# A change to a kernel

A Trainium2 kernel in raw Bass. Each change is traced through the code before it is run; then its result is given, and at the end why.

## The inputs

The reference program's inputs, by name, type and shape:

~~~text
x: float32 [8, 128, 512]
ctx_4096: float32 [8, 128, 512]
pos_BxS2: int32 [8, 128]
mask_BxSxS2_bk0: bool [8, 128, 128]
mask_Bx1x4096_ff1: float32 [8, 1, 512]
mask_BxSxS2_ik0: int32 [8, 128, 128]
L0_xattn_position_bias: float32 [32, 128, 128]
L0_xattn_ln_weight: float32 [512]
L0_xattn_w_q: float32 [4096, 512]
L0_xattn_w_k: float32 [4096, 512]
L0_xattn_w_v: float32 [4096, 512]
L0_xattn_w_out: float32 [512, 4096]
L0_ffn_W_base: float32 [512, 512]
L0_ffn_b_base: float32 [512]
L0_ffn_W_router: float32 [8, 512]
L0_ffn_b_router: float32 [8]
L0_ffn_lora_A: float32 [8, 512, 16]
L0_ffn_lora_B: float32 [8, 16, 512]
L1_xattn_Wq: float32 [64, 128]
L1_xattn_bq: float32 [64]
L1_xattn_Wk: float32 [64, 128]
L1_xattn_bk: float32 [64]
L1_xattn_Wv: float32 [64, 128]
L1_xattn_bv: float32 [64]
L1_xattn_Wo: float32 [128, 64]
L1_xattn_bo: float32 [128]
L1_ffn_weight: int8 [512, 512]
L1_ffn_weight_scales: float16 [512]
L1_ffn_bias: float16 [1, 512]
L2_xattn_Wq: float32 [512, 4096]
L2_xattn_Wk: float32 [512, 1024]
L2_xattn_Wv: float32 [512, 1024]
L2_xattn_Wo: float32 [4096, 512]
L2_ffn_w1: float32 [1376, 512]
L2_ffn_w2: float32 [1376, 512]
L2_ffn_w3: float32 [512, 1376]
L3_xattn_Wq: float32 [512, 4096]
L3_xattn_Wk: float32 [512, 1024]
L3_xattn_Wv: float32 [512, 1024]
L3_xattn_Wo: float32 [4096, 512]
L3_xattn_q_norm_w: float32 [128]
L3_xattn_k_norm_w: float32 [128]
L3_ffn_A_w: float32 [512, 512]
L3_ffn_B_w: float32 [512, 512]
L3_ffn_Wq_w: float32 [16, 512]
L3_ffn_keys: float32 [64, 16]
~~~

## The kernel

This version passes the check below. Parts that the changes do not touch are left out, as marked.

~~~python
import math
from contextlib import ExitStack
import numpy as np
import concourse.bass as bass
from concourse import mybir
F32 = mybir.dt.float32
F32R = mybir.dt.float32r
BF16 = mybir.dt.bfloat16
F16 = mybir.dt.float16
I32 = mybir.dt.int32
I8 = mybir.dt.int8
U8 = mybir.dt.uint8
# ... lines 13 to 19 left out
NT = NB * P
BANK = 512
H = 32
# ... lines 23 to 32 left out
class Steps:
    def __init__(self, engine, sem, base=0):
        self.engine, self.sem, self.base, self.n = engine, sem, base, 0
    def mark(self, ins):
        ins.then_inc(self.sem, 1)
        self.n += 1
    def wait(self):
        self.engine.wait_ge(self.sem, self.base + self.n)
class Stage:
    def __init__(self, nc, name):
        self.nc, self.name, self.ctx, self.sems = nc, name, ExitStack(), []
    def sem(self, name):
        s = self.nc.alloc_semaphore(name=f"{self.name}_{name}")
        self.sems.append(s)
        return s
# ... lines 48 to 59 left out
class Norm:
    def __init__(self, st, space):
# ... lines 62 to 64 left out
        self.var, self.rstd, self.half = space[:, 8, :], space[:, 9, :], space[:, 10, :]
        self.var_ready, self.rstd_ready = st.sem("var_ready"), st.sem("rstd_ready")
        self.half_set = st.sem("half_set")
# ... lines 68 to 84 left out
class TransposedNorm:
    def __init__(self, nc, st, x, ident, h_t, banks, space, h, lnw_in=None, h2=None, sq=None):
        self.nc, self.x, self.ident, self.h_t, self.lnw_in, self.h, self.h2, self.sq = nc, x, ident, h_t, lnw_in, h, h2, sq
        self.tp = [bank.rearrange("p (c n) -> p c n", c=DC) for bank in banks]
        self.norm = Norm(st, space)
        self.rms = lnw_in is not None
        self.src = h2 if self.rms else h
        self.h_ready, self.tp_ready, self.hi_done, self.lo_done, self.own = (
            st.sem(n) for n in ("h_ready", "tp_ready", "hi_done", "lo_done", "norm_own"))
        if self.rms:
            self.ssq, self.ms, self.r2, self.lnw = (space[:, (i + 11) * NB:(i + 11) * NB + n]
                                                    for i, n in enumerate((NB, NB, NB, DC)))
            self.lnw_loaded, self.ssq_ready, self.ms_ready, self.r2_ready, self.ln_ready = (
                st.sem(n) for n in ("lnw_loaded", "ssq_ready", "rms_ready", "r2_ready", "ln_ready"))
# ... lines 99 to 142 left out
    def on_tensor(self, pe):
        for b in range(NB):
# ... lines 145 to 147 left out
            for c in range(DC):
                ins = self.nc.tensor.transpose(self.tp[b % 4][:, c, :], self.src[:, b, c * P:(c + 1) * P], self.ident[:, :])
            ins.then_inc(self.tp_ready, 1)
        pe.wait_ge(self.lo_done, NB)
    def on_scalar(self, act):
# ... lines 153 to 161 left out
        for b in range(NB):
# ... lines 163 to 165 left out
            if self.rms:
                for c in range(DC):
                    ins = nc.scalar.activation(dst[:, c, :], tile[:, c, :], ACT.Copy, scale=self.lnw[:, c:c + 1])
            else:
                ins = nc.scalar.activation(dst, tile, ACT.Copy)
# ... lines 171 to 179 left out
class Rounding:
    SCALE = 2.0 ** 60
    def __init__(self, nc, st, at, flat_in, rounded, first, sizes):
# ... lines 183 to 190 left out
        cols = blocks * NF4_BLOCK
        self.w = at("nf_w", [P, 2, cols])
        self.t = at("nf_t", [P, NF4_RING, cols], BF16)
        self.acc = at("nf_acc", [P, 2, cols])
# ... lines 195 to 197 left out
        self.loaded = [st.sem("nf_loaded0"), st.sem("nf_loaded1")]
        self.stored = [st.sem("nf_stored0"), st.sem("nf_stored1")]
        self.shifts_set, self.own, self.v_ready, self.t_ready, self.t_used, self.done = (
            st.sem(n) for n in ("nf_shifts_set", "nf_own", "nf_v_ready", "nf_t_ready", "nf_t_used", "nf_done"))
# ... lines 202 to 215 left out
    def on_scalar(self, act, count):
        for unit in range(self.act_at, min(self.act_at + count, len(self.sizes) * NF4_UNITS)):
# ... lines 218 to 232 left out
            cols = slice(0, self.width(p))
            self.nc.scalar.activation(self.t[:, m % NF4_RING, cols], self.w[:, p % 2, cols], ACT.Identity,
                                      bias=self.shifts[:, u - 2:u - 1], scale=self.SCALE).then_inc(self.t_ready, 1)
        self.act_at += count
    def on_vector(self, dve, count):
        nc = self.nc
        for unit in range(self.dve_at, min(self.dve_at + count, len(self.sizes) * NF4_UNITS)):
            p, u = unit // NF4_UNITS, unit % NF4_UNITS
            cols, blocks = slice(0, self.width(p)), self.sizes[p]
            w, acc = self.w[:, p % 2, cols], self.acc[:, p % 2, cols]
# ... lines 243 to 264 left out
            else:
# ... lines 266 to 268 left out
                c, t = self.terms[i][1], self.t[:, m % NF4_RING, cols]
# ... lines 270 to 312 left out
def bias_attention_stage(nc, x, ident, ctx_t, h_t, free_at, x_in, ident_in, ctxt_in, pieces_in, mask_in, bias_in, lnw_in,
                         nf4):
    st = Stage(nc, "a0")
    KB = 1024
# ... lines 317 to 351 left out
    raw_loaded = [st.sem(f"raw_loaded{n}") for n in range(4)]
    ctx_loaded = [st.sem(f"ctx_loaded{n}") for n in range(DC)]
    bias_loaded = [st.sem("bias_loaded0"), st.sem("bias_loaded1")]
    (x_loaded, ident_loaded, lnw_loaded, mask_loaded, ctx_hi, ctx_lo, split_own, split_done, a_ready, kept, added, bias_ready,
     neg_set, s_ready, s_used, shift_ready, exp_done, inv_ready, norm_done, t_ready, pt_done, o_ready, o_hi, o_taken, own,
     own_norm, ln_ready, ssq_ready, ms_ready, r2_ready, h_ready, hp_ready, h_hi, h_lo) = (st.sem(n) for n in (
         "x_loaded ident_loaded lnw_loaded mask_loaded ctx_hi ctx_lo split_own split_done a_ready kept added bias_ready "
         "neg_set s_ready s_used shift_ready exp_done inv_ready norm_done t_ready pt_done o_ready o_hi o_taken own "
         "own_norm ln_ready ssq_ready ms_ready r2_ready h_ready hp_ready h_hi h_lo").split())
    weights, tiles = bias_weights(), bias_tiles()
    split_count = counted(weights)
    made_count = counted(tiles)
    kept_count = counted([key for key in tiles if key[0] != "o"])
    added_count = counted([key for key in tiles if key[0] == "o"])
    def bank(key):
        return pa[:, (made_count[key] - 1) % BIAS_RING, :]
    with nc.Block() as block:
# ... lines 369 to 390 left out
        def _(pool):
            def split(key):
                n = split_count[key] - 1
                kind, i = key
                src = raw[:, n % 4, :]
                if kind in "kq":
                    dst = wqk[:, "qk".index(kind)]
                    if i > 0:
                        pool.wait_ge(a_ready, made_count[kind, i - 1, 1])
                elif kind == "v":
                    dst = wv[:, :, :, i % 4, :]
                    if i >= 4:
                        pool.wait_ge(a_ready, made_count["v", i // 4 - 1, NB - 1])
                else:
                    dst = wo[:, i % 2]
                    pool.wait_ge(a_ready, made_count["o", i // 2 - 1, NB - 1] if i >= 2 else made_count["q", 0, 0])
                if kind != "o":
                    src = src.rearrange("p (c n) -> p c n", c=DC)
                pool.wait_ge(raw_loaded[n % 4], 16 * (n // 4 + 1))
                nc.gpsimd.tensor_scalar(dst[:, HI], src, 1.0, 0.0, ALU.mult, ALU.add).then_inc(split_own, 1)
                pool.wait_ge(split_own, n + 1)
                nc.gpsimd.tensor_tensor(dst[:, LO], src, dst[:, HI].bitcast(F32), ALU.subtract).then_inc(split_done, 1)
# ... lines 413 to 464 left out
        def _(pe):
            def tile_of(key):
                n = made_count[key] - 1
# ... lines 468 to 473 left out
                return bank(key)
# ... lines 475 to 482 left out
            def turn(kind, n):
                src = h_t if kind == "q" else ctx_t
                pe.wait_ge(split_done, split_count[kind, n])
                for half in range(2):
                    out = tile_of((kind, n, half))
                    for c in range(DC):
                        ins = mm3(nc, out, lambda p: wqk[:, "qk".index(kind), p, c, :],
                                  lambda p: src[:, p, c, half * BANK:(half + 1) * BANK], c == 0, c == DC - 1)
                    ins.then_inc(a_ready, 1)
            def transpose_h(b):
                pe.wait_ge(h_ready, b + 1)
                if b >= 4:
                    pe.wait_ge(h_lo, b - 3)
# ... lines 496 to 498 left out
            def scores(head, t):
# ... lines 500 to 502 left out
                for i in range(4):
                    cols = slice((4 * t + i) * P, (4 * t + i + 1) * P)
                    ins = nc.tensor.matmul(pscore[:, t, i * P:(i + 1) * P], qt[:, cols], kt[:, cols], start=True, stop=True)
# ... lines 506 to 513 left out
            def weigh(head, t):
                pe.wait_ge(pt_done, 2 * head + t + 1)
                cols = slice(head % 4 * P, (head % 4 + 1) * P)
                for i in range(4):
                    ins = nc.tensor.matmul(ptv[:, t, i * P:(i + 1) * P], v[:, head // 4 % 2, 4 * t + i, cols],
# ... lines 519 to 532 left out
            pe.wait_ge(h_lo, NB)
# ... lines 534 to 562 left out
        def _(act):
            def keep(key):
                kind, n, i = key
                dst = v[:, n % 2, i, :] if kind == "v" else (qt if kind == "q" else kt)[:, i * BANK:(i + 1) * BANK]
                act.wait_ge(a_ready, made_count[key])
                nc.scalar.activation(dst, bank(key), ACT.Copy).then_inc(kept, 1)
# ... lines 569 to 574 left out
            for c in range(DC):
                act.wait_ge(ctx_loaded[c], 16)
                nc.scalar.activation(ctx_t[:, HI, c, :], ctx_raw[:, c, :], ACT.Copy).then_inc(ctx_hi, 1)
# ... lines 578 to 591 left out
            for b in range(NB):
                act.wait_ge(hp_ready, b + 1)
                nc.scalar.activation(h_t[:, HI, :, b * P:(b + 1) * P], ph[b % 4], ACT.Copy).then_inc(h_hi, 1)
# ... lines 595 to 602 left out
            for h in range(H):
                for t in range(2):
                    act.wait_ge(t_ready, 2 * h + t + 1)
                    nc.scalar.activation(pt[:, t, :], ptv[:, t, :], ACT.Copy).then_inc(pt_done, 1)
# ... lines 607 to 612 left out
                if h % 2 == 0 and h > 0:
                    act.wait_ge(a_ready, made_count["o", h // 2 - 1, NB - 1])
                for t in range(2):
                    act.wait_ge(o_ready, 2 * h + t + 1)
                    nc.scalar.activation(ot[:, h % 2, HI, t * BANK:(t + 1) * BANK], ptv[:, t, :], ACT.Copy).then_inc(o_hi, 1)
# ... lines 618 to 627 left out
        def _(dve):
            steps = Steps(dve, own)
            def rest_of_h(b):
                dve.wait_ge(h_hi, b + 1)
                dst = h_t[:, :, :, b * P:(b + 1) * P]
                nc.vector.tensor_tensor(dst[:, LO], ph[b % 4], dst[:, HI].bitcast(F32), ALU.subtract).then_inc(h_lo, 1)
# ... lines 634 to 650 left out
            def rest_of_o(head, t):
                dve.wait_ge(o_hi, 2 * head + t + 1)
                cols = slice(t * BANK, (t + 1) * BANK)
                nc.vector.tensor_tensor(ot[:, head % 2, LO, cols], ptv[:, t, :], ot[:, head % 2, HI, cols].bitcast(F32),
                                        ALU.subtract).then_inc(o_taken, 1)
            def add_output(n, b):
                key = ("o", n, b)
                dve.wait_ge(a_ready, made_count[key])
                if n > 0:
                    dve.wait_ge(added, added_count["o", n - 1, b])
                nc.vector.tensor_tensor(x[:, b, :], bank(key), x[:, b, :], ALU.add).then_inc(added, 1)
# ... lines 662 to 666 left out
            norm.stats_on_vector(nc, Steps(dve, own_norm), x)
# ... lines 668 to 740 left out
def latent_attention_stage(nc, x, ident, ctx_t, h_t, free_at, pieces_in, kq_norm_in):
    st = Stage(nc, "a3")
    KB = 1024
# ... lines 744 to 764 left out
    top, shift, total, inv, qms, qsc, half = (next_at(n, [P, NB]) for n in (
        "top", "shift", "total", "inv", "qms", "qsc", "half"))
# ... lines 767 to 774 left out
    raw_loaded = [st.sem(f"raw_loaded{n}") for n in range(4)]
    (kqw_loaded, const_set, kw_ready, split_own, split_done, a_ready, kv_copied, kept, q_hi, kt_hi, taken, squared, ss_ready, qsc_ready,
     ks_own, ks_ready, krs_ready, kn_ready, s_ready, shift_ready, exp_done, inv_ready, norm_done, t_ready, pt_done,
     o_ready, o_hi, o_taken, own, own_norm, h_ready, hp_ready, h_hi, h_lo) = (st.sem(n) for n in (
         "kqw_loaded const_set kw_ready split_own split_done a_ready kv_copied kept q_hi kt_hi taken squared ss_ready qsc_ready "
         "ks_own ks_ready krs_ready kn_ready s_ready shift_ready exp_done inv_ready norm_done t_ready pt_done "
         "o_ready o_hi o_taken own own_norm h_ready hp_ready h_hi h_lo").split())
    weights, tiles = latent_weights(), latent_tiles()
    split_count = counted(weights)
    made_count = counted(tiles)
# ... lines 785 to 788 left out
    def bank(key):
        return pa[:, (made_count[key] - 1) % LATENT_RING, :]
    def blocks(part, i):
        return 4 * (part % 2) + 2 * i, part // 2
    with nc.Block() as block:
# ... lines 794 to 803 left out
        def _(pool):
            def split(key):
                n = split_count[key] - 1
                kind, i = key
                src = raw[:, n % 4, :]
                if kind == "q":
                    dst = wq
                    if i > 0:
                        pool.wait_ge(a_ready, made_count["q", i - 1, 1])
                elif kind in "kv":
                    dst = wkv[:, :, :, "kv".index(kind), :]
                    if i > 0:
                        pool.wait_ge(a_ready, made_count["kv", i - 1, 3, 1])
                else:
                    dst = wo[:, i % 2]
                    if i >= 2:
                        pool.wait_ge(a_ready, made_count["o", i // 2 - 1, NB - 1])
                if kind != "o":
                    src = src.rearrange("p (c n) -> p c n", c=DC)
                pool.wait_ge(raw_loaded[n % 4], 16 * (n // 4 + 1))
                nc.gpsimd.tensor_scalar(dst[:, HI], src, 1.0, 0.0, ALU.mult, ALU.add).then_inc(split_own, 1)
                pool.wait_ge(split_own, n + 1)
                nc.gpsimd.tensor_tensor(dst[:, LO], src, dst[:, HI].bitcast(F32), ALU.subtract).then_inc(split_done, 1)
# ... lines 827 to 876 left out
        def _(pe):
            def tile_of(key):
                n = made_count[key] - 1
# ... lines 880 to 885 left out
                return bank(key)
            def keys_and_values(n, part, i):
# ... lines 888 to 890 left out
                src = (ctx_t, h_t)[s]
                pe.wait_ge(split_done, split_count["v", n])
                for m in range(2):
                    b = first + m
                    for c in range(DC):
                        ins = mm3(nc, out[:, m * 2 * P:(m + 1) * 2 * P], lambda p: src[:, p, c, b * P:(b + 1) * P],
# ... lines 897 to 918 left out
            def transpose_h(b):
                pe.wait_ge(h_ready, b + 1)
                if b >= 4:
                    pe.wait_ge(h_lo, b - 3)
# ... lines 923 to 966 left out
            pe.wait_ge(h_lo, NB)
# ... lines 968 to 1023 left out
        def _(act):
            def copy_keys(n, part, i):
                key, m = ("kv", n, part, i), 4 * n + part
                act.wait_ge(a_ready, made_count[key])
                src = bank(key).rearrange("p (b w n) -> p b w n", b=2, w=2)
                if kept_count[key] >= 3:
                    act.wait_ge(ks_own, kept_count[key] - 2)
                nc.scalar.activation(k2[:, i, :, :], src[:, :, 0, :], ACT.Square)
                nc.scalar.activation(kn[:, m % 2, 2 * i:2 * i + 2, :], src[:, :, 0, :], ACT.Copy).then_inc(kv_copied, 1)
            def keep_values(n, part, i):
                first, s = blocks(part, i)
                key = ("kv", n, part, i)
                src = bank(key).rearrange("p (b w n) -> p b w n", b=2, w=2)
                nc.scalar.activation(v[:, n % 2, first:first + 2, s, :], src[:, :, 1, :], ACT.Copy).then_inc(kept, 1)
            def queries_hi(head, half):
                key, cols = ("q", head, half), slice(half * BANK, (half + 1) * BANK)
                act.wait_ge(a_ready, made_count[key])
                nc.scalar.activation(q2[:, cols], bank(key), ACT.Square).then_inc(squared, 1)
                nc.scalar.activation(qt[:, HI, cols], bank(key), ACT.Copy).then_inc(q_hi, 1)
            def keys_hi(n, part):
                first, s = blocks(part, 0)
                key = ("kt", n, part)
                act.wait_ge(a_ready, made_count[key])
                nc.scalar.activation(kt[:, n % 2, HI, first:first + 4, s, :], bank(key).rearrange("p (b n) -> p b n", b=4),
                                     ACT.Copy, scale=kw[:, :]).then_inc(kt_hi, 1)
# ... lines 1049 to 1055 left out
            def copy_weights(head, t):
                act.wait_ge(t_ready, 4 * head + t + 1)
                nc.scalar.activation(pt[:, t, :], ptv[:, t % 2, :], ACT.Copy).then_inc(pt_done, 1)
# ... lines 1059 to 1065 left out
            for b in range(NB):
                act.wait_ge(hp_ready, b + 1)
                nc.scalar.activation(h_t[:, HI, :, b * P:(b + 1) * P], ph[b % 4], ACT.Copy).then_inc(h_hi, 1)
            keys_hi(0, 0)
            for part in range(2, 4):
                act.wait_ge(a_ready, made_count["kt", 0, part - 2])
# ... lines 1072 to 1085 left out
            for h in range(H):
# ... lines 1087 to 1104 left out
                if h % 2 == 0 and h > 0:
                    act.wait_ge(a_ready, made_count["o", h // 2 - 1, NB - 1])
                for t in range(2):
                    act.wait_ge(o_ready, 2 * h + t + 1)
                    nc.scalar.activation(ot[:, h % 2, HI, t * BANK:(t + 1) * BANK], ptv[:, t, :], ACT.Copy).then_inc(o_hi, 1)
# ... lines 1110 to 1114 left out
        def _(dve):
            steps, key_steps = Steps(dve, own), Steps(dve, ks_own)
            def rest_of_h(b):
                dve.wait_ge(h_hi, b + 1)
                dst = h_t[:, :, :, b * P:(b + 1) * P]
                nc.vector.tensor_tensor(dst[:, LO], ph[b % 4], dst[:, HI].bitcast(F32), ALU.subtract).then_inc(h_lo, 1)
# ... lines 1121 to 1133 left out
            def rest_of_keys(n, part):
# ... lines 1135 to 1138 left out
                nc.vector.scalar_tensor_tensor(dst[:, LO], bank(key).rearrange("p (b n) -> p b n", b=4), kw[:, :],
                                               dst[:, HI].bitcast(F32), ALU.mult, ALU.subtract).then_inc(taken, 1)
            def rest_of_queries(head, half):
                key, cols = ("q", head, half), slice(half * BANK, (half + 1) * BANK)
                dve.wait_ge(q_hi, q_count[key])
                nc.vector.tensor_tensor(qt[:, LO, cols], bank(key), qt[:, HI, cols].bitcast(F32), ALU.subtract
                                        ).then_inc(taken, 1)
            def mean_squares(head):
                key = ("ss", head)
                dve.wait_ge(a_ready, made_count[key])
                nc.vector.tensor_scalar(qms[:, :], bank(key)[:, 0:NB], P * 1e-6, None, ALU.add).then_inc(ss_ready, 1)
# ... lines 1150 to 1163 left out
            def rest_of_o(head, t):
                dve.wait_ge(o_hi, 2 * head + t + 1)
                cols = slice(t * BANK, (t + 1) * BANK)
                nc.vector.tensor_tensor(ot[:, head % 2, LO, cols], ptv[:, t, :], ot[:, head % 2, HI, cols].bitcast(F32),
                                        ALU.subtract).then_inc(o_taken, 1)
            def add_output(n, b):
                key = ("o", n, b)
                dve.wait_ge(a_ready, made_count[key])
                if n > 0:
                    dve.wait_ge(taken, taken_count["o", n - 1, b])
                nc.vector.tensor_tensor(x[:, b, :], bank(key), x[:, b, :], ALU.add).then_inc(taken, 1)
            dve.wait_ge(const_set, 2)
            norm.stats_on_vector(nc, Steps(dve, own_norm), x)
# ... lines 1177 to 1256 left out
    return [(h // 2 - 1, b) for b in range(4, NB)] if h else []
def rope_tiles():
    def halves(kind, *heads):
        return [(kind, n, half) for n in heads for half in range(2)]
    order = [("v", 0, b) for b in range(NB)] + halves("r", 0, 1) + halves("k", 0, 1, 2, 3)
    order += [("v", 1, b) for b in range(NB)] + halves("k", 4, 5, 6) + halves("q", 0) + halves("k", 7) + halves("q", 1)
    for h in range(H + 1):
        order += halves("q", h + 2) if h + 2 < H else []
        order += [("o", *key) for key in rope_outputs(h)]
    return order
def rope_attention_stage(nc, x, ident, ctx_t, h_t, where, pieces_in, mask_in, pos_in, iota_in, tables_in, nf4):
    st = Stage(nc, "a2")
    KB = 1024
    def at(offset, name, shape, dt=F32):
        return nc.alloc_sbuf_tensor_at(f"a2_{name}", shape, dt, offset=offset)
    ctx_at, ht_at, free_at = where
    kt_at, v_at, wv_at = free_at, free_at + 32 * KB, free_at + 96 * KB
    kt = at(kt_at, "kt", [P, 8, NT])
    v = at(v_at, "v", [P, NB, 8 * P])
    cos = at(free_at + 64 * KB, "cos", [P, NT])
    sin = at(free_at + 68 * KB, "sin", [P, NT])
    rot = at(free_at + 72 * KB, "rot", [P, 2, 2, BANK])
    raw = at(free_at + 80 * KB, "raw", [P, 4, D])
    wqk = at(free_at + 88 * KB, "wqk", [P, 2, 2, DC, P], F32R)
    pos_i = at(kt_at, "pos_i", [P, NT], I32)
    pos = at(kt_at + 4 * KB, "pos", [P, NT])
    below = at(kt_at + 8 * KB, "below", [P, NT])
    mask = at(kt_at + 12 * KB, "mask", [P, NB, P], I32)
    hn = at(kt_at + 16 * KB, "hn", [P, NB, D])
    hot = at(ht_at, "hot", [P, DC, NT], F32R)
    pair = at(ht_at + 16 * KB, "pair", [P, 2, DC, 2, P], F32R)
    tab = at(ht_at + 24 * KB, "tab", [P, DC, 2, P])
    wv = at(wv_at, "wv", [P, 2, DC, 4, P], F32R)
    qt = at(wv_at, "qt", [P, NT])
    wo = at(wv_at + 4 * KB, "wo", [P, 3, 2, D], F32R)
    ot = at(ctx_at, "ot", [P, 3, 2, NT], F32R)
    prob = at(ctx_at + 24 * KB, "prob", [P, NB, P])
    pt = at(ctx_at + 28 * KB, "pt", [P, 2, BANK])
    place = [free_at + 112 * KB]
    def next_at(name, shape, dt=F32):
        size = int(np.prod(shape[1:])) * (2 if dt == BF16 else 4)
        place[0] += -(-size // 32) * 32
        return at(place[0] - -(-size // 32) * 32, name, shape, dt)
    neg = next_at("neg", [P, NB, P], BF16)
    ident_bf = next_at("ident_bf", [P, P], BF16)
    top, shift, total, inv = (next_at(n, [P, NB]) for n in ("top", "shift", "total", "inv"))
    space = next_at("space", [P, 11 * NB])
    iota = next_at("iota", [P, DC])
    rounding = Rounding(nc, st, next_at, *nf4)
    pa = st.ps("pa", [P, ROPE_RING, BANK])
    pscore = st.ps("pscore", [P, 2, BANK])
    ptv = st.ps("ptv", [P, 2, BANK])
    ph = [t[:, n, :].rearrange("p (c n) -> p c n", c=DC) for t in (pscore, ptv) for n in range(2)]
    norm = Norm(st, space)
# ... lines 1311 to 1320 stand in the diff
    taken_count = counted([key for key in tiles if key[0] != "v"])
    kept_count = counted([key for key in tiles if key[0] == "v"])
    sum_count = counted([key for key in tiles if key[0] in "kq"])
    turned = [key for key in weights if key[0] in "kq"]
    def bank(key):
        return pa[:, (made_count[key] - 1) % ROPE_RING, :]
    def side(step):
        return (2, 1, 2) if step < 14 else (2, 0, 2)
    with nc.Block() as block:
        @block.sync
        def _(sp):
            for n, key in enumerate(weights):
                if n >= 4:
                    sp.wait_ge(split_done, n - 3)
                sp.dma_start(raw[:, n % 4, :], pieces_in[n, :, :]).then_inc(raw_loaded[n % 4], 16)
                if n == 3:
                    sp.dma_start(pos_i[:, :], pos_in.rearrange("(o b) t -> o (b t)", o=1).broadcast_to([P, NT])
                                 ).then_inc(tab_loaded, 16)
                    sp.dma_start(iota[:, :], iota_in).then_inc(tab_loaded, 16)
                    for w in range(2):
                        sp.dma_start(tab[:, :, w, :], tables_in[w].rearrange("(c p) d -> p c d", p=P)
                                     ).then_inc(tab_loaded, 16)
                    sp.dma_start(mask[:, :, :], mask_in.rearrange("b q k -> q b k")).then_inc(mask_loaded, 16)
        @block.gpsimd
        def _(pool):
            def split(key):
                n = split_count[key] - 1
                kind, i = key
                src = raw[:, n % 4, :]
                if kind in "kq":
                    m = turned.index(key)
                    dst = wqk[:, m % 2]
                    if m >= 2:
                        pool.wait_ge(a_ready, made_count[(*turned[m - 2], 1)])
                elif kind == "v":
                    dst = wv[:, :, :, i % 4, :]
                    if i >= 4:
                        pool.wait_ge(a_ready, made_count["v", 0, NB - 1])
                else:
                    dst = wo[:, i % 3]
                    if i >= 3:
                        pool.wait_ge(a_ready, made_count["o", (i - 3) // 2, NB - 1])
                    else:
                        pool.wait_ge(a_ready, made_count["v", 1, NB - 1])
                if kind != "o":
                    src = src.rearrange("p (c n) -> p c n", c=DC)
                pool.wait_ge(raw_loaded[n % 4], 16 * (n // 4 + 1))
                nc.gpsimd.tensor_scalar(dst[:, HI], src, 1.0, 0.0, ALU.mult, ALU.add).then_inc(split_own, 1)
                pool.wait_ge(split_own, n + 1)
                nc.gpsimd.tensor_tensor(dst[:, LO], src, dst[:, HI].bitcast(F32), ALU.subtract).then_inc(split_done, 1)
            def add_turned(kind, n, half):
                cols = slice(half * BANK, (half + 1) * BANK)
                dst = qt[:, cols] if kind == "q" else kt[:, n, cols]
                slot = (sum_count[kind, n, half] - 1) % 2
                pool.wait_ge(a_taken, taken_count[kind, n, half])
                nc.gpsimd.tensor_tensor(dst, rot[:, slot, 0, :], rot[:, slot, 1, :], ALU.add).then_inc(sum_done, 1)
# ... lines 1377 to 1388 left out
            nc.gpsimd.tensor_scalar(ident_bf[:, :], ident[:, :], 1.0, 0.0, ALU.mult, ALU.add).then_inc(mask_set, 1)
            pool.wait_ge(mask_loaded, 16)
            nc.gpsimd.tensor_scalar(neg[:, :, :], mask[:, :, :], 0.0, NEG, ALU.is_equal, ALU.mult).then_inc(mask_set, 1)
            pool.wait_ge(mask_set, 2)
# ... lines 1393 to 1425 left out
        def _(pe):
            def tile_of(key):
                n = made_count[key] - 1
                if n >= ROPE_RING:
# ... lines 1430 to 1432 left out
                    else:
                        pe.wait_ge(a_taken, taken_count[last])
                return bank(key)
# ... lines 1436 to 1443 left out
            def turn(kind, n, half):
                src = h_t if kind == "q" else ctx_t
# ... lines 1446 to 1448 left out
                for c in range(DC):
                    ins = mm3(nc, out, lambda p: wqk[:, slot, p, c, :],
                              lambda p: src[:, p, c, half * BANK:(half + 1) * BANK], c == 0, c == DC - 1)
# ... lines 1452 to 1459 left out
            def transpose_h(b):
                pe.wait_ge(h_ready, b + 1)
                if b >= 4:
                    pe.wait_ge(h_lo, b - 3)
# ... lines 1464 to 1466 left out
            def scores(head, t):
                if t == 0:
                    pe.wait_ge(sum_done, sum_count["q", head, 1])
# ... lines 1470 to 1473 left out
                for i in range(4):
                    cols = slice((4 * t + i) * P, (4 * t + i + 1) * P)
                    ins = nc.tensor.matmul(pscore[:, t, i * P:(i + 1) * P], qt[:, cols], kt[:, head // 4, cols],
# ... lines 1477 to 1497 left out
                              i == 0, i == 1)
                ins.then_inc(a_ready, 1)
            values(0)
            pe.wait_ge(pair_ready, 1)
            pe.wait_ge(hot_ready, DC)
            for w in range(2):
                table(w, 0)
                table(w, 1)
            for b in range(4):
                transpose_h(b)
            for half in range(2):
                turn("k", 0, half)
            for b in range(4, NB):
                transpose_h(b)
            for n in range(1, 4):
                turn("k", n, 0)
                turn("k", n, 1)
            values(1)
            for n in range(4, 7):
                turn("k", n, 0)
                turn("k", n, 1)
            pe.wait_ge(h_lo, NB)
            turn("q", 0, 0)
            turn("q", 0, 1)
            turn("k", 7, 0)
            turn("k", 7, 1)
            pe.wait_ge(mask_set, 2)
            scores(0, 0)
            scores(0, 1)
            turn("q", 1, 0)
            turn("q", 1, 1)
            pe.wait_ge(v_kept, 2 * NB)
            for h in range(H):
                transpose_weights(h, 0)
                transpose_weights(h, 1)
                if h + 1 < H:
                    scores(h + 1, 0)
                    scores(h + 1, 1)
                if h + 2 < H:
                    turn("q", h + 2, 0)
                weigh(h, 0)
                weigh(h, 1)
                if h + 2 < H:
                    turn("q", h + 2, 1)
                if h % 2:
                    pe.wait_ge(split_done, split_count["o", h])
                    pe.wait_ge(o_taken, 2 * h + 2)
                for key in rope_outputs(h):
                    output(*key)
            for key in rope_outputs(H):
                output(*key)
        @block.scalar
        def _(act):
            def keep_values(quad, b):
# ... lines 1552 to 1557 stand in the diff
                    b = 4 * t + i
                    ins = nc.scalar.activation(prob[:, b, :], pscore[:, t, i * P:(i + 1) * P], ACT.Exp,
                                               bias=shift[:, b:b + 1], accum_out=total[:, b:b + 1])
                ins.then_inc(exp_done, 1)
            for b in range(NB):
                keep_values(0, b)
            act.wait_ge(rounding.shifts_set, 15)
            rounding.load(act, 0)
            rounding.load(act, 1)
# ... lines 1567 to 1577 stand in the diff
                    act.wait_ge(t_ready, 2 * h + t + 1)
# ... lines 1579 to 1584 stand in the diff
                    act.wait_ge(o_ready, 2 * h + t + 1)
# ... lines 1586 to 1591 stand in the diff
        @block.vector
        def _(dve):
            def keep_table(w, half):
                key = ("r", w, half)
                dve.wait_ge(a_ready, made_count[key])
                nc.vector.tensor_scalar((cos, sin)[w][:, half * BANK:(half + 1) * BANK], bank(key), ROOT_SCALE, None,
                                        ALU.mult).then_inc(a_taken, 1)
            def rest_of_h(b):
                dve.wait_ge(h_hi, b + 1)
                dst = h_t[:, :, :, b * P:(b + 1) * P]
                nc.vector.tensor_tensor(dst[:, LO], ph[b % 4], dst[:, HI].bitcast(F32), ALU.subtract).then_inc(h_lo, 1)
            def rotate(kind, n, half):
                key, cols = (kind, n, half), slice(half * BANK, (half + 1) * BANK)
                src, m = bank(key), sum_count[key] - 1
                dve.wait_ge(a_ready, made_count[key])
                if m >= 2:
# ... lines 1608 to 1617 stand in the diff
                dve.wait_ge(s_ready, 2 * head + t + 1)
                steps.mark(nc.vector.reduce_max(top[:, bs], pscore[:, t, :].rearrange("p (b k) -> p b k", k=P), AX.X))
                steps.wait()
                nc.vector.tensor_scalar(shift[:, bs], top[:, bs], -1.0, None, ALU.mult).then_inc(shift_ready, 1)
            def inverse(head, t):
                bs = slice(4 * t, 4 * t + 4)
                dve.wait_ge(exp_done, 2 * head + t + 1)
                nc.vector.reciprocal(inv[:, bs], total[:, bs]).then_inc(inv_ready, 1)
            def rest_of_o(head, t):
                dve.wait_ge(o_hi, 2 * head + t + 1)
                cols = slice(t * BANK, (t + 1) * BANK)
                nc.vector.tensor_tensor(ot[:, head % 3, LO, cols], ptv[:, t, :], ot[:, head % 3, HI, cols].bitcast(F32),
                                        ALU.subtract).then_inc(o_taken, 1)
            def add_output(n, b):
                key = ("o", n, b)
                dve.wait_ge(a_ready, made_count[key])
                if n > 0:
                    dve.wait_ge(a_taken, taken_count["o", n - 1, b])
                nc.vector.tensor_tensor(x[:, b, :], bank(key), x[:, b, :], ALU.add).then_inc(a_taken, 1)
            norm.stats_on_vector(nc, Steps(dve, own_norm), x)
            dve.wait_ge(tab_loaded, 64)
            steps.mark(nc.vector.tensor_scalar(below[:, :], pos_i[:, :], 0.0, float(MAX_POS), ALU.is_lt, ALU.mult))
            steps.mark(nc.vector.tensor_copy(pos[:, :], pos_i[:, :]))
            steps.wait()
            steps.mark(nc.vector.tensor_tensor(pos[:, :], pos[:, :], below[:, :], ALU.add))
            steps.wait()
            steps.mark(nc.vector.tensor_scalar(pos[:, :], pos[:, :], 0.0, MAX_POS - 1.0, ALU.max, ALU.min))
            steps.mark(nc.vector.tensor_copy(pair[:, HI, :, :, :], tab[:, :, :, :]))
            steps.wait()
            nc.vector.tensor_tensor(pair[:, LO, :, :, :], tab[:, :, :, :], pair[:, HI, :, :, :].bitcast(F32),
                                    ALU.subtract).then_inc(pair_ready, 1)
            for c in range(DC):
                nc.vector.tensor_scalar(hot[:, c, :], pos[:, :], iota[:, c:c + 1], None, ALU.is_equal).then_inc(hot_ready, 1)
            dve.wait_ge(norm.rstd_ready, 1)
            for b in range(NB):
                norm.apply(nc, b, hn[:, b, :], x).then_inc(h_ready, 1)
            for w in range(2):
                keep_table(w, 0)
                keep_table(w, 1)
            for b in range(4):
                rest_of_h(b)
            rotate("k", 0, 0)
            rotate("k", 0, 1)
            for b in range(4, NB):
                rest_of_h(b)
            for n in range(1, 4):
                rotate("k", n, 0)
                rotate("k", n, 1)
            rounding.on_vector(dve, 3 * NB)
            for key in (("k", 4), ("k", 5), ("k", 6), ("q", 0), ("k", 7)):
                rotate(*key, 0)
                rotate(*key, 1)
            shifts(0, 0)
# ... lines 1671 to 1697 left out
            dve.wait_ge(a_taken, taken_count["o", H // 2 - 1, NB - 1])
    st.close()
E0, R0 = 8, 16
def ffn0_stage(nc, x, ident, h_t, base_in, side_in, lora_b_in, b_base_in, b_router_in, ctx_t, ctx_kept):
    st = Stage(nc, "f0")
# ... lines 1703 to 1724 left out
    (loaded, loaded_side, side_split, base_split, side_ready, side_used, own, gate_ready, tr_ready, tr_hi, tr_lo,
     out_ready, out_used, ranked, ctx_stored) = (st.sem(n) for n in (
# ... lines 1727 to 1730 left out
    with nc.Block() as block:
# ... lines 1732 to 1781 left out
        def _(act):
            norm.on_scalar(act)
            for t in range(2):
                act.wait_ge(tr_ready, t + 1)
                nc.scalar.activation(gated[:, HI, 4 * t:4 * t + 4, :].rearrange("p b n -> p (b n)"), p_tr[:, t, :],
                                     ACT.Copy).then_inc(tr_hi, 1)
# ... lines 1788 to 1854 left out
def norm_natural_stage(nc, name, x, h):
    st = Stage(nc, name)
    norm = Norm(st, st.sb("space", [P, 11 * NB]))
    own, done = st.sem("own"), st.sem("done")
# ... lines 1859 to 1871 left out
def patch_attention_stage(nc, x, h, ident, ctx_in, mask_in, wqk_in, wv_in, wo_in, bqk_in, flag_in, bv_in, bo_in):
    st = Stage(nc, "a1")
# ... lines 1874 to 1909 left out
    (w_loaded, w_split, own, split_hi, split, pj_ready, pj_used, q_hi, k_ready, kd_hi, kd_lo, v_ready, vp_hi, vp_ready,
     mask_ready, sc_ready, sc_used, e_ready, exp_done, tr_ready, tr_hi, tr_used, pv_ready, o_ready, o_seen, ot_ready,
     ot_copied, g_ready, g_hi, g_lo, y_ready, y_used, x_done, zeros_set, pool_own, kd_part, mask_seen) = (st.sem(n) for n in names)
    loaded = [st.sem("loaded0"), st.sem("loaded1")]
    mask_again = [st.sem("mask_again0"), st.sem("mask_again1")]
# ... lines 1915 to 1917 left out
    def wait(engine, sem, value):
        if not (isinstance(value, int) and value <= 0):
            engine.wait_ge(sem, value)
# ... lines 1921 to 1932 left out
    with nc.Block() as block:
        @block.sync
        def _(sp):
# ... lines 1936 to 1943 left out
            def load_mask(b, slot, sem):
                sp.dma_start(mask[:, slot, :], mask_in[bass.ds(b, 1), :].broadcast_to([P, D])).then_inc(sem, 16)
# ... lines 1946 to 2085 left out
        def _(act):
            def split_his(b, slot):
                wait(act, pj_ready, b * PJ)
                nc.scalar.activation(hp[:, HI, :], h[:, bass.ds(b, 1), :].rearrange("p o n -> p (o n)"),
                                     ACT.Copy).then_inc(split_hi, 1)
                nc.scalar.activation(cp[:, HI, :], ctx[:, slot, :], ACT.Copy).then_inc(split_hi, 1)
# ... lines 2092 to 2095 left out
            def keys_hi(n, pslot, bslot, s, b):
                act.wait_ge(k_ready, b + 1)
                wait(act, sc_ready, n * 2 - 2)
                for i in range(4):
                    ins = nc.scalar.activation(kd[rows(i), pslot, HI, :, i, :], k32[rows(i), bslot, :, s * P:(s + 1) * P],
                                               ACT.Copy)
                ins.then_inc(kd_hi, 1)
            def values_hi(b, slot):
                act.wait_ge(v_ready, b + 1)
                nc.scalar.activation(vp[:, slot, HI, :, :, 0:DH].rearrange("p s h d -> p (s h) d"),
                                     v32[:, :, :].rearrange("p s (h d) -> p (s h) d", d=DH), ACT.Copy).then_inc(vp_hi, 1)
# ... lines 2107 to 2110 left out
            def weights_hi(n):
                for t in range(2):
                    act.wait_ge(tr_ready, n * 2 + (t + 1))
                    nc.scalar.activation(ep[:, HI, t, :, :].rearrange("p i j -> p (i j)"), ptr[:, t, :], ACT.Copy).then_inc(tr_hi, 1)
            def patch(b, slot, s, has1, has2):
# ... lines 2116 to 2127 left out
                if s == 3:
# ... lines 2129 to 2132 left out
                    nc.scalar.activation(o_all[:, bass.ds(b, 1), :].rearrange("p o n -> p (o n)"), pot[0:DK, :],
                                         ACT.Copy).then_inc(ot_copied, 1)
# ... lines 2135 to 2158 left out
            for b in range(NB):
# ... lines 2160 to 2163 left out
                nc.scalar.activation(gp[:, b % 2, HI, :], o_all[:, b, :], ACT.Copy).then_inc(g_hi, 1)
        @block.vector
        def _(dve):
# ... lines 2167 to 2177 left out
            def split_los(b, slot):
                for i, (dst, src) in enumerate(((hp, h[:, bass.ds(b, 1), :].rearrange("p o n -> p (o n)")), (cp, ctx[:, slot, :]))):
                    dve.wait_ge(split_hi, b * 2 + (i + 1))
                    nc.vector.tensor_tensor(dst[:, LO, :], src, dst[:, HI, :].bitcast(F32), ALU.subtract).then_inc(split, 1)
# ... lines 2182 to 2271 left out
def ffn1_stage(nc, x, h, ident_bf, weight_in, scales_in, bias_in):
    st = Stage(nc, "f1")
# ... lines 2274 to 2287 left out
    (loaded, w_ready, own, q_ready, tp_ready, qt_ready, acc_ready, y_ready, x_done) = (st.sem(n) for n in (
        "loaded", "w_ready", "own", "q_ready", "tp_ready", "qt_ready", "acc_ready", "y_ready", "x_done"))
    with nc.Block() as block:
# ... lines 2291 to 2296 left out
        def _(act):
            act.wait_ge(loaded, 48)
            nc.scalar.activation(w[:, :, :], words[:, :, :].bitcast(I8), ACT.Copy).then_inc(w_ready, 1)
            for b in range(NB):
# ... lines 2301 to 2303 left out
                nc.scalar.activation(qt[:, b % 2, :, :].rearrange("p c t -> p (c t)"), tp[:, b % 2, 0:D],
                                     ACT.Copy).then_inc(qt_ready, 1)
# ... lines 2306 to 2353 left out
def ffn2_stage(nc, x, ident, h_t, rounded, ctx_t, ctx_kept):
    st = Stage(nc, "f2")
# ... lines 2356 to 2359 left out
    cols = st.sb("cols", [P, 2, DC, P])
# ... lines 2361 to 2368 left out
    loaded = [st.sem("loaded0"), st.sem("loaded1")]
    (ctx_loaded, tr_ready, tr_hi, tr_used, g_ready, silu_done, a_done, g_used, a_hi, a_lo, d_ready, d_used, own) = (
        st.sem(n) for n in ("ctx_loaded", "tr_ready", "tr_hi", "tr_used", "g_ready", "silu_done", "a_done", "g_used",
# ... lines 2372 to 2375 left out
    with nc.Block() as block:
        @block.sync
        def _(sp):
            def load(start, slot):
                sp.dma_start(rows[:, slot, 0, :], w1[bass.ds(start, P), :]).then_inc(loaded[slot], 16)
                sp.dma_start(rows[:, slot, 1, :], w2[bass.ds(start, P), :]).then_inc(loaded[slot], 16)
                sp.dma_start(cols[:, slot, :, :], w3[:, bass.ds(start, P)].rearrange("(c p) h -> p c h", p=P)
# ... lines 2383 to 2394 left out
        def _(pe):
# ... lines 2396 to 2405 left out
            for n, start in turns:
                pe.wait_ge(loaded[n % 2], (n // 2 + 1) * 48)
                for which in range(3):
# ... lines 2409 to 2411 left out
                    for c in range(DC):
                        src = rows[:, n % 2, which, c * P:(c + 1) * P] if which < 2 else cols[:, n % 2, c, :]
                        ins = nc.tensor.transpose(ptr[:, k % 2, c * P:(c + 1) * P], src, ident[:, :])
# ... lines 2415 to 2433 left out
        def _(act):
            norm.on_scalar(act)
            for n, start in turns:
                for which in range(3):
# ... lines 2438 to 2443 left out
                    nc.scalar.activation(tr_dst(n, which, HI), ptr[:, k % 2, :], ACT.Copy).then_inc(tr_hi, 1)
                for half in range(2):
# ... lines 2446 to 2453 left out
                    nc.scalar.activation(a[:, n % 2, HI, half * BANK:(half + 1) * BANK], a32[:, half, :],
                                         ACT.Copy).then_inc(a_hi, 1)
# ... lines 2456 to 2496 left out
def ffn3_stage(nc, x, ident, h_t, a_in, b_in, router_in, keys_in):
    st = Stage(nc, "f3")
# ... lines 2499 to 2520 left out
    (small_loaded, a_loaded, b_loaded, own, small_split, a_split, b_split, q_ready, q_hi, q_lo, s_ready, shift_ready,
     exp_done, z_ready, z_used, tr_ready, tr_hi, tr_used, o_ready, x_done) = (st.sem(n) for n in (
# ... lines 2523 to 2526 left out
    with nc.Block() as block:
# ... lines 2528 to 2587 left out
        def _(act):
            norm.on_scalar(act)
            for half in range(2):
                act.wait_ge(q_ready, half + 1)
                nc.scalar.activation(q[:, HI, half * BANK:(half + 1) * BANK], pq[0:RD3, :], ACT.Copy).then_inc(q_hi, 1)
# ... lines 2593 to 2595 left out
            for b in range(NB):
# ... lines 2597 to 2599 left out
                nc.scalar.activation(zt[:, b % 2, HI, :, :].rearrange("p c t -> p (c t)"), ptr[:, b % 2, :],
                                     ACT.Copy).then_inc(tr_hi, 1)
        @block.vector
        def _(dve):
# ... lines 2604 to 2612 left out
            for half in range(2):
                dve.wait_ge(q_hi, half + 1)
                cols = slice(half * BANK, (half + 1) * BANK)
                nc.vector.tensor_tensor(q[:, LO, cols], pq[0:RD3, :], q[:, HI, cols].bitcast(F32), ALU.subtract).then_inc(q_lo, 1)
# ... lines 2617 to 2666 left out
def store_stage(nc, x, out):
    st = Stage(nc, "store")
    stored = st.sem("stored")
# ... lines 2670 to 2678 left out
    for kind, n in order:
# ... lines 2680 to 2684 left out
def rope_tables():
    inv_freq = (1.0 / np.float32(10000.0) ** (np.arange(0, P, 2, dtype=np.float32) / np.float32(P))).astype(np.float32)
    freqs = np.arange(MAX_POS, dtype=np.float32)[:, None] * inv_freq[None, :]
    both = np.concatenate([freqs, freqs], axis=1)
    sin = np.sin(both)
    sin[:, :P // 2] *= -1
    return np.stack([np.cos(both), sin]).astype(np.float32)
def program(nc, ins, out):
# ... lines 2693 to 2695 left out
    with ExitStack() as ctx:
# ... lines 2697 to 2704 left out
        with nc.sbuf_tensor("h_t0", [P, 2, DC, NT], F32R) as h_t:
# ... lines 2706 to 2709 left out
        with nc.sbuf_tensor("h_nat", [P, NB, D], F32) as h:
# ... lines 2711 to 2714 left out
            with nc.sbuf_tensor("ident_bf", [P, P], BF16) as ident_bf:
                made = Stage(nc, "ib")
                done = made.sem("done")
# ... lines 2718 to 2724 left out
        with nc.sbuf_tensor("h_t1", [P, 2, DC, NT], F32R) as h_t:
# ... lines 2726 to 2774 left out
~~~

## The check

Each version is built for the chip and then run in the instruction-level simulator with its race detector on. The run must end, and the outputs must be finite and agree with the reference within bounds. A version can fail by a data race, a semaphore race, a deadlock, NaN or inf, wrong values, a read of memory that it has not written, or a refusal by the build. The simulator fills memory that was never written with NaN and refuses most reads of bytes that still belong to an earlier tile.

## Change 1, to the kernel above

~~~diff
--- before.py
+++ after.py
@@ -1311,10 +1311,10 @@
     raw_loaded = [st.sem(f"raw_loaded{n}") for n in range(4)]
     (split_own, split_done, a_ready, a_taken, v_kept, sum_done, s_ready, shift_ready, exp_done, inv_ready, norm_done,
      t_ready, pt_done, o_ready, o_hi, o_taken, own, tab_loaded, mask_loaded, pair_ready, hot_ready, h_ready, hp_ready,
-     h_hi, h_lo, mask_set, own_norm) = (st.sem(n) for n in (
+     h_hi, h_lo, mask_set, own_norm, swapped) = (st.sem(n) for n in (
          "split_own split_done a_ready a_taken v_kept sum_done s_ready shift_ready exp_done inv_ready norm_done "
          "t_ready pt_done o_ready o_hi o_taken own tab_loaded mask_loaded pair_ready hot_ready h_ready hp_ready "
-         "h_hi h_lo mask_set own_norm").split())
+         "h_hi h_lo mask_set own_norm swapped").split())
     weights, tiles = rope_weights(), rope_tiles()
     split_count = counted(weights)
     made_count = counted(tiles)
@@ -1552,6 +1552,13 @@
                 key = ("v", quad, b)
                 act.wait_ge(a_ready, made_count[key])
                 nc.scalar.activation(v[:, b, quad * BANK:(quad + 1) * BANK], bank(key), ACT.Copy).then_inc(v_kept, 1)
+            def swap_halves(kind, n, half):
+                src, m = bank((kind, n, half)), sum_count[kind, n, half] - 1
+                act.wait_ge(a_ready, made_count[kind, n, half])
+                if m >= 2:
+                    act.wait_ge(sum_done, m - 1)
+                nc.scalar.activation(rot[0:64, m % 2, 1, :], src[64:128, :], ACT.Copy)
+                nc.scalar.activation(rot[64:128, m % 2, 1, :], src[0:64, :], ACT.Copy).then_inc(swapped, 1)
             def exps(head, t):
                 act.wait_ge(shift_ready, 2 * head + t + 1)
                 for i in range(4):
@@ -1567,11 +1574,22 @@
             for b in range(NB):
                 act.wait_ge(hp_ready, b + 1)
                 nc.scalar.activation(h_t[:, HI, :, b * P:(b + 1) * P], ph[b % 4], ACT.Copy).then_inc(h_hi, 1)
+                if b == 3:
+                    swap_halves("k", 0, 0)
+                    swap_halves("k", 0, 1)
+            for n in range(1, 4):
+                swap_halves("k", n, 0)
+                swap_halves("k", n, 1)
             for b in range(NB):
                 keep_values(1, b)
                 rounding.on_scalar(act, 3)
+            for key in (("k", 4), ("k", 5), ("k", 6), ("q", 0), ("k", 7)):
+                swap_halves(*key, 0)
+                swap_halves(*key, 1)
             exps(0, 0)
+            swap_halves("q", 1, 0)
             exps(0, 1)
+            swap_halves("q", 1, 1)
             rounding.on_scalar(act, side(0)[0])
             for h in range(H):
                 for t in range(2):
@@ -1579,6 +1597,8 @@
                     nc.scalar.activation(pt[:, t, :], ptv[:, t, :], ACT.Copy).then_inc(pt_done, 1)
                 if h + 1 < H:
                     exps(h + 1, 0)
+                if h + 2 < H:
+                    swap_halves("q", h + 2, 0)
                 if h >= 3:
                     act.wait_ge(a_ready, made_count["o", (h - 3) // 2, NB - 1])
                 for t in range(2):
@@ -1586,6 +1606,8 @@
                     nc.scalar.activation(ot[:, h % 3, HI, t * BANK:(t + 1) * BANK], ptv[:, t, :], ACT.Copy).then_inc(o_hi, 1)
                 if h + 1 < H:
                     exps(h + 1, 1)
+                if h + 2 < H:
+                    swap_halves("q", h + 2, 1)
                 rounding.on_scalar(act, sum(side(h)[1:]) + side(h + 1)[0])
             rounding.on_scalar(act, NF4_UNITS * len(rounding.sizes))
             rounding.finish(act)
@@ -1608,10 +1630,9 @@
                     dve.wait_ge(sum_done, m - 1)
                 if m == 0:
                     dve.wait_ge(a_taken, taken_count["r", 1, 1])
+                dve.wait_ge(swapped, m + 1)
                 nc.vector.tensor_tensor(rot[:, m % 2, 0, :], src, cos[:, cols], ALU.mult)
-                nc.vector.tensor_tensor(rot[0:64, m % 2, 1, :], src[64:128, :], sin[0:64, cols], ALU.mult)
-                nc.vector.tensor_tensor(rot[64:128, m % 2, 1, :], src[0:64, :], sin[64:128, cols],
-                                        ALU.mult).then_inc(a_taken, 1)
+                nc.vector.tensor_tensor(rot[:, m % 2, 1, :], rot[:, m % 2, 1, :], sin[:, cols], ALU.mult).then_inc(a_taken, 1)
             steps = Steps(dve, own)
             def shifts(head, t):
                 bs = slice(4 * t, 4 * t + 4)
~~~

### Trace

1. Hunks in diff order.
 - Semaphores: one name, `swapped`, added to both tuple and string of stage a2.
 - ACT helper `swap_halves`: reads the PSUM bank of a tile, writes `rot[:, m % 2, 1, :]`, waits `a_ready` and `sum_done`, increments `swapped`.
 - ACT prologue: swaps of k0 after b == 3, of k1 to k3 after the h_t loop, of k4, k5, k6, q0, k7 after the second value quad, of q1 around `exps(0, 1)`.
 - ACT head loop: two swaps of q h+2 per head, two hunks.
 - DVE `rotate`: new wait on `swapped`; two half-partition products from PSUM become one in-place product on `rot[:, m % 2, 1, :]`.

2. Names and counts. The tuple gains `swapped` last and the string gains it last, so the unpack matches. `swapped` is raised only by ACT, once per swap, on the second activation. `sum_count` and `bank` are defined at stage level before the block. The stage gains one semaphore and no memory.

3. Operand legality. `nc.scalar.activation(rot[0:64, m % 2, 1, :], src[64:128, :], ACT.Copy)` reads 64 partitions of fp32 PSUM from partition 64 and writes SBUF from partition 0; the other activation is the mirror. ScalarE may read PSUM, and the starts are quadrant boundaries. The removed DVE lines also took PSUM partitions 64:128 to output 0:64. The new DVE product has two SBUF inputs, `rot` and `sin`, both starting at partition 0. By the Trainium skill's VectorE page the hang condition needs two SBUF inputs that start in different quadrants, so it does not arise. Output and first input are the same bytes with the same pattern, not a shifted overlap.

4. Values. Before: rot1[0:64] = src[64:128]·sin[0:64] and rot1[64:128] = src[0:64]·sin[64:128]. After: rot1 holds the swapped src, then the full-width product with `sin[:, cols]`. Row by row these are the same products; the fp32 copy adds no narrowing, since `rot` is fp32. The sign in the table's first half is still applied to output rows 0 to 63.

5. Order of m. `sum_count` follows the tile order: k0 to k3 give m = 0 to 7, then k4, k5, k6 give 8 to 13, q0 gives 14, 15, k7 gives 16, 17, q1 gives 18, 19, and q(h+2) gives 20 + 2h onward. ACT swaps in that order: k0, k1 to k3, the tuple `("k", 4), ("k", 5), ("k", 6), ("q", 0), ("k", 7)`, q1, then q2 to q31. The last is h = 29, q31 half 1, m = 79: 80 increments for 80 rotates. `dve.wait_ge(swapped, m + 1)` therefore names the right swap each time.

6. Does the swap overwrite a slot that Pool still reads? Slot m % 2 was last read by the sum of m−2. `act.wait_ge(sum_done, m - 1)` means sums 0 to m−2 are done. For m = 2 it waits for 1, so sum 0; for m = 20 it waits for 19, so sum 18. DVE accesses of m−2 precede Pool's read through `pool.wait_ge(a_taken, ...)`. The slot is free.

7. Is the first activation, which has no increment, visible to DVE? The second, adjacent on ACT, carries `swapped`. The skill calls ACT strict FIFO, but issue order alone is not completion. What helps is that the signal is attached to the later engine instruction. `copy_keys` and `exps` signal a group on its last activation in the same way; that is supporting evidence rather than a rule.

8. PSUM bank. ACT reads after `a_ready` reaches `made_count` of the tile, so PE has finished. DVE reads `src` for the cos product only after `swapped`, so ACT and DVE do not meet in that bank. PE reuses the bank after `pe.wait_ge(a_taken, taken_count[last])`; that increment sits on DVE's last product, which follows `swapped`. The ACT read is thus covered by a chain PE already waits on. No collision.

9. Memory of `rot`: offset 72 KiB from free_at, 2·2·512·4 = 8 KiB, ending at 80 KiB where `raw` starts; `sin` occupies 68 to 72 KiB. `rot` has no alias in this stage, so ACT writing m = 0 earlier than DVE used to is harmless. The moved `sin` read is still by the DVE after `a_taken` for r(1, 1) at m == 0.

10. Deadlock, prologue. ACT raises `h_hi` four times, then waits for k0. PE does four `transpose_h`, then `turn("k", 0, half)`, then transposes 4 to 7. DVE does `rest_of_h` 0 to 3, then the k0 rotates. k0 occupies tiles 12 and 13, whose ring predecessors lie at or before the tables, which DVE copied earlier. So ACT gets k0 before it needs `hp_ready` 5, and DVE gets `swapped` before `rest_of_h(4)`. Had the swaps stood after b = 7, transposes could have jammed; at b == 3 they match PE and DVE.

11. k1 to k3: PE turns them before `values(1)`, ACT swaps before `keep_values(1, b)`, DVE rotates before `rounding.on_vector(dve, 3 * NB)`. The value tiles wait for the k banks through DVE, which no rounding unit precedes. Then 24 rounding units stand on both ACT and DVE before k4. PE's k4 needs v banks, released by `keep_values`, already behind ACT. The Pool order around `add_turned` is partly left out; its sums need `a_taken`, which the swaps let arrive.

12. q1. PE: scores(0, 0), scores(0, 1), turn q1 halves. ACT: exps(0, 0), swap, exps(0, 1), swap. The swap of half 0 (m = 18) waits for sum 16, a k7 sum. DVE after `shifts(0, 0)` is left out. `exps(0, 1)` needs `shifts(0, 1)`, so a DVE rotate of q1 half 1 ahead of that shift would close a cycle; the printed lines do not show one.

13. Head loop, middle trip h = 10. ACT: pt copies, exps(11, 0), swap q12 half 0, ot copies, exps(11, 1), swap q12 half 1. PE: transposes(10), scores(11), turn q12 half 0, weigh(10), turn q12 half 1. Swap half 0 waits for a turn that precedes weigh, whose pt copies ACT has already issued. m = 36 waits for sum 34, q11 half 0, rotated a trip earlier. Swap half 1 waits for the turn after weigh(10), which needs only pt. The swap depends on no DVE rotate of its own trip.

14. Could turn q12 half 0 wait for an output bank that DVE frees only after something ACT does later? PE already performs that turn before weigh(10), and ot(10) and the end-of-trip rounding units come after weigh on ACT. A DVE add placed behind those would already stop the earlier code, so half 0 adds no cycle. Half 1 is the less covered case: its bank may depend on a DVE add whose place among lines 1671 to 1697 is left out. ACT now holds rounding units behind that swap.

15. Last trips: h = 29 swaps q31; h = 30 and 31 skip it, as PE skips its turns. No wait on `swapped` exceeds 80.

16. Weighing. Values, slot reuse, bank reuse and semaphore counts close. The riskiest new access is ACT's PSUM read of `bank(key)`, closed by `dve.wait_ge(swapped, m + 1)` ahead of the `a_taken` increment that PE waits for. What remains is the left-out DVE order in the head loop, where a cycle is possible but nothing printed forms one. The forecast is a pass, with deadlock as the main alternative.

Verdict before the run: it passes the check (chance of passing: 85 in 100).

### Result

The version passed the check. It also gave the right result on a Trainium2 chip.

## Why change 1 passed

A near version failed with a data race:

~~~text
PsumBankConflict: PSUM bank conflict (core 0): DVE READ(a2_pa) and the earlier Activation READ(a2_pa) both use PSUM bank 0, partitions 0-31, and nothing orders them: the earlier instruction is Activation instruction #1327 and engine DVE is only synchronized with Activation instructions through #1325.
Prior Instruction I-18615 : ACT Activation out=[dt.float32@a2_rot_14225_set+131584:[[2048, 64], [1, 512]]] in=[dt.float32@a2_pa_set:[[2048, 64], [1, 512]], 0, 1, 0] func=ActivationFunctionType.Copy  update:S[a2_swapped]++1
[cut]
~~~

From that version to this one:

~~~diff
--- before.py
+++ after.py
@@ -1631,6 +1631,6 @@
                 if m == 0:
                     dve.wait_ge(a_taken, taken_count["r", 1, 1])
+                dve.wait_ge(swapped, m + 1)
                 nc.vector.tensor_tensor(rot[:, m % 2, 0, :], src, cos[:, cols], ALU.mult)
-                dve.wait_ge(swapped, m + 1)
                 nc.vector.tensor_tensor(rot[:, m % 2, 1, :], rot[:, m % 2, 1, :], sin[:, cols], ALU.mult).then_inc(a_taken, 1)
             steps = Steps(dve, own)
~~~

The place most easily broken is the PSUM bank that `rotate` and `swap_halves` share. ACT reads it twice (`src[64:128, :]`, then `src[0:64, :]`), and DVE reads the same `src` for the cos product. For this tile both wait only for PE through `a_ready`; their waits on `sum_done`, and on `a_taken` at m == 0, concern earlier tiles, so none of these orders the two readers. The line that does is `dve.wait_ge(swapped, m + 1)`, placed before the product that reads `src`.

In the near version that wait stood after the cos product. It still protected the in-place product with `sin`, but not DVE's read of the PSUM tile. The message names Activation #1327, the instruction with `update:S[a2_swapped]++1`: its input starts at partition 0 of the bank, and its output offset 131584 = 64·2048 + 512 is slot 0, plane 1, partition 64. It is thus the second activation of a swap. DVE was synchronized only through #1325. The DVE reader is not in the printed part of the message; the repair changes only the place of the wait relative to the cos product, which reads `src`, so that product is the reader.

The deciding rule is in the message and in the Trainium skill's PSUM page: two engines in one bank and quadrant at once collide, reads against reads included. Before the change only DVE read these tiles, so the hazard did not exist. The near version on a chip: not run.

The trace in hindsight. Step 8 decided it: DVE reads `src` "only after `swapped`". Step 13 is false at "m = 36 waits for sum 34": q12 half 0 has m = 20 + 2·10 = 40 and waits for sum 38, which is q11 half 0. Step 10 is false at "transposes could have jammed": by the printed waits, transposes 4 to 7 need `h_lo` of at most 4, which `rest_of_h` 0 to 3 already supply. Step 7 rests on the signal on the later activation; FIFO issue is what the skill states. Steps 11 to 14 rest partly on left-out DVE, Pool or `tile_of` lines; the passing run settles that no deadlock arose there.

To carry over. When a second engine is given a read of a PSUM tile, check that the engine that reads later waits for the other's last read before its own first read of that bank, not only before its use of the copied data.
